# A change to a kernel

A Trainium2 kernel in raw Bass. Each change is traced through the code before it is run; then its result is given, and at the end why.

## The inputs

From the reference program:

~~~python
kernel_name = 'mk_dlrm_tower_d1_rec_r8_2b502e'
~~~

The reference program's inputs, by name, type and shape:

~~~text
r_dense_features: float32 [512, 128]
ids: int32 [512, 26]
tbl_0: float32 [12500, 128]
tbl_1: float32 [12500, 128]
tbl_2: float32 [1000, 128]
tbl_3: float32 [125000, 128]
tbl_4: float32 [1250, 128]
tbl_5: float32 [12500, 128]
tbl_6: float32 [1250, 128]
tbl_7: float32 [12500, 128]
tbl_8: float32 [1250, 128]
tbl_9: float32 [12500, 128]
tbl_10: float32 [1000, 128]
tbl_11: float32 [12500, 128]
tbl_12: float32 [1000, 128]
tbl_13: float32 [1000, 128]
tbl_14: float32 [1250, 128]
tbl_15: float32 [1000, 128]
tbl_16: float32 [1000, 128]
tbl_17: float32 [12500, 128]
tbl_18: float32 [1250, 128]
tbl_19: float32 [12500, 128]
tbl_20: float32 [1250, 128]
tbl_21: float32 [1250, 128]
tbl_22: float32 [1250, 128]
tbl_23: float32 [1250, 128]
tbl_24: float32 [1000, 128]
tbl_25: float32 [1000, 128]
W_top1: float32 [607, 512]
b_top1: float32 [512]
W_top2: float32 [512, 256]
b_top2: float32 [256]
W_top3: float32 [256, 1]
~~~

## The kernel

This version passes the check below.

~~~python
from contextlib import ExitStack
import numpy as np
import concourse.bass as bass
from concourse import mybir
F32 = mybir.dt.float32
F16 = mybir.dt.float16
BF16 = mybir.dt.bfloat16
I32 = mybir.dt.int32
ALU = mybir.AluOpType
ACT = mybir.ActivationFunctionType
P = 128
BATCH = 512
D = 128
TABLES = 26
SLOTS = TABLES + 1
SLOT_PITCH = 32
HID1, HID2 = 512, 256
TILES = BATCH // P
RESIDENT = 6
GATHERED = TABLES - RESIDENT
GROUP = 4
LOAD_GROUPS = [range(f, min(f + GROUP, GATHERED)) for f in range(0, GATHERED, GROUP)]
NG = len(LOAD_GROUPS)
T_BANKS = 5
ROWS_PER_PART = 8
MAX_RESIDENT_ROWS = 2048
LATE = 3
QUADS = 4
MATMULS = P // QUADS
CHUNK = 4
CHUNKS = MATMULS // CHUNK
PROD_BANKS = 5
PROD_W = QUADS * SLOTS
PROD_ROWS = (QUADS - 1) * SLOT_PITCH + SLOTS
HALF = (SLOTS - 1) // 2
ROW_PITCH = 40
K_ROWS = 9
K_PAIRS = K_ROWS * HALF
K_TILES = SLOTS // K_ROWS
AFTER_DENSE, AFTER_PAIRS, AFTER_LAYER1, AFTER_LAYER2 = range(4)
FILL = [[0, 1, 2, 3]] * (TILES - 2) + [[0]]
LOOKUPS = [(r, slice(0, BATCH if r < RESIDENT - LATE else BATCH - P)) for r in range(RESIDENT)]
LOOKUPS += [(r, slice(BATCH - P, BATCH)) for r in range(RESIDENT - LATE, RESIDENT)]
LATE_AFTER = {1: RESIDENT, 2: RESIDENT + 1, 3: RESIDENT + 2}
WARM_UP = 9
B1, B2, W3, ROW_ID = 0, HID1 // P, HID1 // P + HID2 // P, HID1 // P + 2 * (HID2 // P)
N_COLS = ROW_ID + ROWS_PER_PART
def build(nc, dense_t, ids, resident_ids, resident, gathered, w1_pairs, w1_dense, w2, columns, out):
    part_rows = resident[0].shape[0] // ROWS_PER_PART
    assert all(t.shape[0] == part_rows * ROWS_PER_PART <= MAX_RESIDENT_ROWS for t in resident)
    assert part_rows <= P
    with ExitStack() as ctx:
        def sb(name, shape, dt=F32):
            return ctx.enter_context(nc.sbuf_tensor(name, shape, dt))
        def sem(name):
            return ctx.enter_context(nc.semaphore(name))
        ids_sb = sb("ids_sb", [P, TILES, GATHERED], I32)
        emb = sb("emb", [P, 2, GATHERED, D])
        ident = sb("ident", [P, P])
        table = sb("table", [part_rows, RESIDENT, ROWS_PER_PART * D])
        rest = sb("rest", [part_rows, LATE, ROWS_PER_PART * D])
        low = sb("low", [part_rows, LATE, ROWS_PER_PART, D], BF16)
        ids_i = sb("ids_i", [part_rows, RESIDENT, BATCH], I32)
        ids_h = sb("ids_h", [part_rows, 2, BATCH], F16)
        mask = sb("mask", [part_rows, LATE, ROWS_PER_PART, BATCH], BF16)
        known = sb("known", [D, 1 + RESIDENT, BATCH])
        xT = sb("xT", [D, 2, MATMULS, QUADS, SLOT_PITCH])
        inter = sb("inter", [P, SLOTS, MATMULS])
        inter_s = sb("inter_s", [P, SLOTS * (ROW_PITCH + 1) + 1])
        pairs_s = sb("pairs_s", [P, K_TILES, K_PAIRS])
        pairs = sb("pairs", [P, K_TILES, P])
        w1p_sb = sb("w1p_sb", [P, K_TILES, HID1])
        w1d_sb = sb("w1d_sb", [P, 2, HID1])
        w1_sum = sb("w1_sum", [P, HID1])
        w2_sb = sb("w2_sb", [P, HID1 // P, HID2])
        col_sb = sb("col_sb", [P, N_COLS])
        h1 = sb("h1", [P, HID1 // P, P])
        h2 = sb("h2", [P, HID2 // P, P])
        first = sb("first", [1, 2])
        y_row = sb("y_row", [1, BATCH])
        bank = [ctx.enter_context(nc.psum_tensor(f"bank{i}", [P, 512], F32)) for i in range(8)]
        p_bank = bank[2:2 + PROD_BANKS]
        look_bank = [p_bank[0], p_bank[1]]
        t_bank = [p_bank[3], p_bank[4], bank[7], bank[0], bank[1]]
        pt_bank = p_bank[0:K_TILES]
        l1_bank = [bank[0], bank[1]]
        l2_bank = [p_bank[0], p_bank[1]]
        y_bank = p_bank[2]
        s_ids = sem("s_ids")
        s_idb = [sem(f"s_idb{r}") for r in range(RESIDENT)]
        s_table = [sem(f"s_table{r}") for r in range(RESIDENT)]
        s_dense = sem("s_dense")
        s_w1p = sem("s_w1p")
        s_w1d = sem("s_w1d")
        s_w2 = sem("s_w2")
        s_col = sem("s_col")
        s_gather = [[sem(f"s_gather{b}_{g}") for g in range(NG)] for b in range(2)]
        s_first = sem("s_first")
        s_zero = sem("s_zero")
        s_ident = sem("s_ident")
        s_pad = sem("s_pad")
        s_clear = sem("s_clear")
        s_w1sum = sem("s_w1sum")
        s_idh = sem("s_idh")
        s_mask = sem("s_mask")
        s_rest = sem("s_rest")
        s_low = sem("s_low")
        s_look = sem("s_look")
        s_known = sem("s_known")
        s_tr = sem("s_tr")
        s_pack = [sem(f"s_pack{g}") for g in range(NG)]
        s_pack_known = sem("s_pack_known")
        s_prod = sem("s_prod")
        s_take_dve = sem("s_take_dve")
        s_take_act = sem("s_take_act")
        s_blk = sem("s_blk")
        s_wrap = sem("s_wrap")
        s_pick_dve = sem("s_pick_dve")
        s_pick_act = sem("s_pick_act")
        s_ptr = sem("s_ptr")
        s_pair_dve = sem("s_pair_dve")
        s_pair_act = sem("s_pair_act")
        s_l1 = sem("s_l1")
        s_h1_act = sem("s_h1_act")
        s_h1_dve = sem("s_h1_dve")
        s_l2 = sem("s_l2")
        s_h2_act = sem("s_h2_act")
        s_h2_dve = sem("s_h2_dve")
        s_l3 = sem("s_l3")
        s_y = sem("s_y")
        s_out = sem("s_out")
        blocks = inter_s[:, 0:SLOTS * ROW_PITCH].rearrange("s (g f) -> s g f", f=ROW_PITCH)
        def upper_halves(words):
            return words.bitcast(BF16).rearrange("p (k d two) -> p k d two", k=ROWS_PER_PART, two=2)[:, :, :, 1]
        def by_row(words):
            return words.rearrange("p (k d) -> p k d", k=ROWS_PER_PART)
        def partners(k):
            first = (ROW_PITCH + 1) * K_ROWS * k + 1
            rows = inter_s[:, first:first + K_ROWS * (ROW_PITCH + 1)]
            return rows.rearrange("s (g f) -> s g f", g=K_ROWS)[:, :, 0:HALF]
        def picked(k):
            return pairs_s[:, k, :].rearrange("s (g f) -> s g f", g=K_ROWS)
        def slots(t, first, n):
            return xT[:, t % 2, :, :, first:first + n].rearrange("d j q f -> d q j f")
        def pack(t, g):
            n = len(LOAD_GROUPS[g])
            return (slots(t, 1 + RESIDENT + LOAD_GROUPS[g].start, n),
                    t_bank[g % T_BANKS][:, 0:n * P].rearrange("d (f q j) -> d q j f", f=n, q=QUADS))
        def take(c, q):
            rows = slice(32 * q, 32 * q + SLOTS)
            src = p_bank[c % PROD_BANKS][rows, 0:CHUNK * PROD_W].rearrange("p (j n) -> p j n", j=CHUNK)
            src = src[:, :, q * SLOTS:(q + 1) * SLOTS].rearrange("p j g -> p g j")
            return inter[rows, :, CHUNK * c:CHUNK * (c + 1)], src
        block = ctx.enter_context(nc.Block())
        @block.sync
        def _(sp):
            sp.dma_start(ids_sb[:], ids.rearrange("(t s) f -> s t f", s=P)).then_inc(s_ids, 16)
            for r in range(RESIDENT):
                if r >= 1:
                    sp.dma_start(ids_i[:, r, :], resident_ids[r].partition_broadcast(part_rows)).then_inc(s_idb[r], 16)
                sp.dma_start(table[:, r, :], resident[r].rearrange("(p k) d -> p (k d)", k=ROWS_PER_PART)
                             ).then_inc(s_table[r], 16)
            sp.dma_start(known[:, 0, :], dense_t).then_inc(s_dense, 16)
            sp.dma_start(w1d_sb[:], w1_dense.rearrange("(c p) n -> p c n", p=P)).then_inc(s_w1d, 16)
            sp.dma_start(w1p_sb[0:K_PAIRS], w1_pairs.rearrange("(k p) n -> p k n", p=K_PAIRS)).then_inc(s_w1p, 16)
            sp.dma_start(w2_sb[:], w2.rearrange("(c p) n -> p c n", p=P)).then_inc(s_w2, 16)
            sp.wait_ge(s_y, TILES)
            sp.dma_start(out.rearrange("b o -> o b"), y_row[:]).then_inc(s_out, 16)
            sp.wait_ge(s_out, 16)
        @block.gpsimd
        def _(pool):
            nc.gpsimd.memset(ident[:], 0.0).then_inc(s_zero, 1)
            pool.wait_ge(s_zero, 1)
            nc.gpsimd.affine_select(out=ident[:], in_=ident[:], compare_op=ALU.not_equal, fill=1.0, base=0,
                                    pattern=[[-1, P]], channel_multiplier=1).then_inc(s_ident, 1)
            for b in range(2):
                nc.gpsimd.memset(xT[:, b, :, :, SLOTS:SLOT_PITCH], 0.0).then_inc(s_pad, 1)
            pool.wait_ge(s_ids, 16)
            for t in range(TILES):
                for g in range(NG):
                    if t >= 2:
                        pool.wait_ge(s_tr, NG * (t - 2) + g + 1)
                    for f in LOAD_GROUPS[g]:
                        nc.gpsimd.indirect_dma_start(
                            out=emb[:, t % 2, f, :], out_offset=None, in_=gathered[f],
                            in_offset=bass.IndirectOffsetOnAxis(ap=ids_sb[:, t, f:f + 1], axis=0),
                        ).then_inc(s_gather[t % 2][g], 16)
        @block.tensor
        def _(pe):
            def look_up(n):
                r, samples = LOOKUPS[n]
                dst = look_bank[n % 2][:, 0:samples.stop - samples.start]
                if n >= 2:
                    pe.wait_ge(s_known, n - 1)
                pe.wait_ge(s_table[r], 16)
                for part in range(3):
                    if part == 1:
                        pe.wait_ge(s_rest, r + 1)
                    if part == 2:
                        pe.wait_ge(s_low, r + 1)
                    src = [upper_halves(table[:, r, :]), upper_halves(rest[:, r % LATE, :]), low[:, r % LATE]][part]
                    for k in range(ROWS_PER_PART):
                        if part == 0:
                            pe.wait_ge(s_mask, r * ROWS_PER_PART + k + 1)
                        mm = nc.tensor.matmul(dst, src[:, k, :], mask[:, r % LATE, k, samples],
                                              start=(part == 0 and k == 0),
                                              stop=(part == 2 and k == ROWS_PER_PART - 1))
                mm.then_inc(s_look, 1)
            def turn(t, g):
                if t >= 1 and g in (0, 1):
                    pe.wait_ge(s_take_dve, (t - 1) * CHUNKS + g + 4)
                    pe.wait_ge(s_take_act, (t - 1) * CHUNKS + g + 4)
                if t >= 1 and g in (3, 4):
                    pe.wait_ge((s_h1_act, s_h1_dve)[g - 3], t)
                if g >= T_BANKS:
                    pe.wait_ge(s_pack[g - T_BANKS], t + 1)
                pe.wait_ge(s_gather[t % 2][g], (t // 2 + 1) * 16 * len(LOAD_GROUPS[g]))
                for i, f in enumerate(LOAD_GROUPS[g]):
                    mm = nc.tensor.transpose(t_bank[g % T_BANKS][:, i * P:(i + 1) * P],
                                             emb[:, t % 2, f, :], ident[:])
                mm.then_inc(s_tr, 1)
            def fill(t, place):
                if t + 1 < TILES and place < len(FILL[t]):
                    turn(t + 1, FILL[t][place])
            def interact(t):
                pe.wait_ge(s_pad, 2)
                pe.wait_ge(s_pack_known, t + 1)
                for g in range(NG):
                    pe.wait_ge(s_pack[g], t + 1)
                if t >= 1:
                    pe.wait_ge(s_y, t)
                for c in range(CHUNKS):
                    if c >= PROD_BANKS:
                        pe.wait_ge(s_take_dve, t * CHUNKS + c - PROD_BANKS + 1)
                        pe.wait_ge(s_take_act, t * CHUNKS + c - PROD_BANKS + 1)
                    for i in range(CHUNK):
                        x = xT[:, t % 2, c * CHUNK + i, :, :]
                        mm = nc.tensor.matmul(p_bank[c % PROD_BANKS][0:PROD_ROWS, i * PROD_W:(i + 1) * PROD_W],
                                              x.rearrange("d q f -> d (q f)")[:, 0:PROD_ROWS], x[:, :, 0:SLOTS],
                                              start=True, stop=True)
                    mm.then_inc(s_prod, 1)
            def mlp(t):
                pe.wait_ge(s_w1sum, 1)
                pe.wait_ge(s_w1p, 16)
                def layer1(n, weights, x, last):
                    return nc.tensor.matmul(l1_bank[n // 2][:, (n % 2) * P:(n % 2 + 1) * P],
                                            weights[:, n * P:(n + 1) * P], x,
                                            start=(weights is w1_sum and n % 2 == 0), stop=last,
                                            skip_group_check=True)
                for n in range(HID1 // P):
                    layer1(n, w1_sum, known[:, 0, t * P:(t + 1) * P], False)
                fill(t, AFTER_DENSE)
                for k in range(K_TILES):
                    if k == K_TILES - 1:
                        pe.wait_ge(s_pick_dve, t + 1)
                    else:
                        pe.wait_ge(s_pick_act, t * 2 + k + 1)
                    nc.tensor.transpose(pt_bank[k][0:K_PAIRS, 0:P], pairs_s[:, k, :], ident[:]).then_inc(s_ptr, 1)
                    if k == 0:
                        fill(t, AFTER_PAIRS)
                pe.wait_ge(s_pair_act, t * 2 + 1)
                for n in range(HID1 // P):
                    layer1(n, w1p_sb[0:K_PAIRS, 0, :], pairs[0:K_PAIRS, 0, :], False)
                for n in range(HID1 // P):
                    for k in range(1, K_TILES):
                        if n == 0 and k == 1:
                            pe.wait_ge(s_pair_act, t * 2 + 2)
                        elif n == 0:
                            pe.wait_ge(s_pair_dve, t + 1)
                        mm = layer1(n, w1p_sb[0:K_PAIRS, k, :], pairs[0:K_PAIRS, k, :], k == K_TILES - 1)
                    if n % 2:
                        mm.then_inc(s_l1, 1)
                fill(t, AFTER_LAYER1)
                pe.wait_ge(s_w2, 16)
                for half in range(2):
                    pe.wait_ge((s_h1_act, s_h1_dve)[half], t + 1)
                    for m in range(HID2 // P):
                        for c in (2 * half, 2 * half + 1):
                            mm = nc.tensor.matmul(l2_bank[m][:, 0:P], w2_sb[:, c, m * P:(m + 1) * P], h1[:, c, :],
                                                  start=(c == 0), stop=(c == HID1 // P - 1))
                        if half == 1:
                            mm.then_inc(s_l2, 1)
                fill(t, AFTER_LAYER2)
                for m in range(HID2 // P):
                    pe.wait_ge((s_h2_act, s_h2_dve)[m], t + 1)
                    mm = nc.tensor.matmul(y_bank[0:1, 0:P], col_sb[:, W3 + m:W3 + m + 1], h2[:, m, :],
                                          start=(m == 0), stop=(m == HID2 // P - 1))
                mm.then_inc(s_l3, 1)
            pe.wait_ge(s_ident, 1)
            for _ in range(WARM_UP):
                nc.tensor.matmul(look_bank[1][:, 0:P], ident[:], ident[:], start=True, stop=True)
            for r in range(RESIDENT - 1):
                look_up(r)
            for g in range(NG):
                turn(0, g)
            look_up(RESIDENT - 1)
            for t in range(TILES):
                interact(t)
                mlp(t)
                if t + 1 < TILES:
                    for g in range(len(FILL[t]), NG):
                        turn(t + 1, g)
                        if t + 1 == TILES - 1 and g in LATE_AFTER:
                            look_up(LATE_AFTER[g])
        @block.vector
        def _(dve):
            def pack_group(t, g):
                dve.wait_ge(s_tr, t * NG + g + 1)
                if t >= 2:
                    dve.wait_ge(s_prod, (t - 1) * CHUNKS)
                nc.vector.tensor_copy(*pack(t, g)).then_inc(s_pack[g], 1)
            def fill(t, place):
                if t + 1 < TILES and place < len(FILL[t]):
                    pack_group(t + 1, FILL[t][place])
            nc.vector.memset(first[:], 0.0).then_inc(s_first, 1)
            nc.vector.memset(inter[:], 0.0).then_inc(s_clear, 1)
            dve.wait_ge(s_col, 16)
            for r in range(RESIDENT):
                dve.wait_ge(s_idh, r + 1)
                if r >= LATE:
                    dve.wait_ge(s_look, r - LATE + 1)
                for k in range(ROWS_PER_PART):
                    nc.vector.tensor_scalar(mask[:, r % LATE, k, :], ids_h[:, r % 2, :],
                                            col_sb[0:part_rows, ROW_ID + k:ROW_ID + k + 1], None,
                                            ALU.is_equal).then_inc(s_mask, 1)
                dve.wait_ge(s_table[r], 16)
                nc.vector.tensor_tensor(by_row(rest[:, r % LATE, :]), by_row(table[:, r, :]),
                                        upper_halves(table[:, r, :]), ALU.subtract).then_inc(s_rest, 1)
                dve.wait_ge(s_rest, r + 1)
                nc.vector.tensor_tensor(low[:, r % LATE], by_row(rest[:, r % LATE, :]),
                                        upper_halves(rest[:, r % LATE, :]), ALU.subtract).then_inc(s_low, 1)
            for g in range(0, NG, 2):
                pack_group(0, g)
            dve.wait_ge(s_w1d, 16)
            nc.vector.tensor_tensor(w1_sum[:], w1d_sb[:, 0, :], w1d_sb[:, 1, :], ALU.add).then_inc(s_w1sum, 1)
            dve.wait_ge(s_clear, 1)
            for t in range(TILES):
                for c in range(CHUNKS):
                    dve.wait_ge(s_prod, t * CHUNKS + c + 1)
                    for q in (0, 1):
                        last = nc.vector.tensor_copy(*take(c, q))
                    last.then_inc(s_take_dve, 1)
                dve.wait_ge(s_take_dve, (t + 1) * CHUNKS)
                dve.wait_ge(s_take_act, (t + 1) * CHUNKS)
                if t >= 1:
                    dve.wait_ge(s_pick_act, t * 2)
                for rows in (slice(0, K_ROWS), slice(K_ROWS, SLOTS)):
                    nc.vector.transpose(blocks[:, rows, 0:MATMULS], inter[:, rows, :]).then_inc(s_blk, 1)
                dve.wait_ge(s_blk, 2 * t + 2)
                nc.vector.tensor_copy(blocks[:, SLOTS - HALF:SLOTS, SLOTS:SLOTS + HALF],
                                      blocks[:, SLOTS - HALF:SLOTS, 0:HALF]).then_inc(s_wrap, 1)
                dve.wait_ge(s_wrap, t + 1)
                nc.vector.tensor_copy(picked(2), partners(2)).then_inc(s_pick_dve, 1)
                fill(t, AFTER_DENSE)
                dve.wait_ge(s_ptr, t * K_TILES + 3)
                nc.vector.tensor_copy(pairs[0:K_PAIRS, 2, :], pt_bank[2][0:K_PAIRS, 0:P]).then_inc(s_pair_dve, 1)
                dve.wait_ge(s_l1, t * 2 + 2)
                for n in (2, 3):
                    last = nc.vector.tensor_scalar(h1[:, n, :], l1_bank[1][:, (n - 2) * P:(n - 1) * P],
                                                   col_sb[:, B1 + n:B1 + n + 1], 0.0, ALU.add, ALU.max)
                last.then_inc(s_h1_dve, 1)
                fill(t, AFTER_LAYER1)
                dve.wait_ge(s_l2, t * 2 + 2)
                nc.vector.tensor_scalar(h2[:, 1, :], l2_bank[1][:, 0:P], col_sb[:, B2 + 1:B2 + 2], 0.0,
                                        ALU.add, ALU.max).then_inc(s_h2_dve, 1)
                if t + 1 < TILES:
                    for g in range(0, NG, 2):
                        if g not in FILL[t]:
                            pack_group(t + 1, g)
        @block.scalar
        def _(act):
            def pack_group(t, g):
                act.wait_ge(s_tr, t * NG + g + 1)
                if t >= 2:
                    act.wait_ge(s_prod, (t - 1) * CHUNKS)
                nc.scalar.copy(*pack(t, g)).then_inc(s_pack[g], 1)
            def fill(t, place):
                if t + 1 < TILES and place < len(FILL[t]):
                    pack_group(t + 1, FILL[t][place])
            def pack_known(t):
                if t >= 2:
                    act.wait_ge(s_prod, (t - 1) * CHUNKS)
                nc.scalar.copy(slots(t, 0, 1 + RESIDENT),
                               known[:, :, t * P:(t + 1) * P].rearrange("d f (q j) -> d q j f", q=QUADS)
                               ).then_inc(s_pack_known, 1)
            def keep(n):
                r, samples = LOOKUPS[n]
                act.wait_ge(s_look, n + 1)
                nc.scalar.copy(known[:, 1 + r, samples],
                               look_bank[n % 2][:, 0:samples.stop - samples.start]).then_inc(s_known, 1)
            act.dma_start(ids_i[:, 0, :], resident_ids[0].partition_broadcast(part_rows)).then_inc(s_idb[0], 16)
            act.dma_start(col_sb[:], columns).then_inc(s_col, 16)
            act.wait_ge(s_first, 1)
            nc.scalar.activation(first[0:1, 1:2], first[0:1, 0:1], ACT.Relu)
            for r in range(RESIDENT):
                act.wait_ge(s_idb[r], 16)
                if r >= 2:
                    act.wait_ge(s_mask, (r - 1) * ROWS_PER_PART)
                nc.scalar.copy(ids_h[:, r % 2, :], ids_i[:, r, :]).then_inc(s_idh, 1)
                if r >= 2:
                    keep(r - 2)
            keep(RESIDENT - 2)
            for g in range(1, NG, 2):
                pack_group(0, g)
            keep(RESIDENT - 1)
            act.wait_ge(s_known, RESIDENT)
            act.wait_ge(s_dense, 16)
            pack_known(0)
            for t in range(TILES):
                if t == 0:
                    act.wait_ge(s_clear, 1)
                else:
                    act.wait_ge(s_blk, 2 * t)
                for c in range(CHUNKS):
                    act.wait_ge(s_prod, t * CHUNKS + c + 1)
                    for q in (2, 3):
                        last = nc.scalar.copy(*take(c, q))
                    last.then_inc(s_take_act, 1)
                for k in (0, 1):
                    if k == 0:
                        act.wait_ge(s_blk, 2 * t + 1)
                    else:
                        act.wait_ge(s_wrap, t + 1)
                    nc.scalar.copy(picked(k), partners(k)).then_inc(s_pick_act, 1)
                    act.wait_ge(s_ptr, t * K_TILES + k + 1)
                    nc.scalar.copy(pairs[0:K_PAIRS, k, :], pt_bank[k][0:K_PAIRS, 0:P]).then_inc(s_pair_act, 1)
                fill(t, AFTER_PAIRS)
                act.wait_ge(s_l1, t * 2 + 1)
                for n in (0, 1):
                    last = nc.scalar.activation(h1[:, n, :], l1_bank[0][:, n * P:(n + 1) * P], ACT.Relu,
                                                bias=col_sb[:, B1 + n:B1 + n + 1])
                last.then_inc(s_h1_act, 1)
                if t + 2 < TILES:
                    pack_known(t + 1)
                act.wait_ge(s_l2, t * 2 + 1)
                nc.scalar.activation(h2[:, 0, :], l2_bank[0][:, 0:P], ACT.Relu,
                                     bias=col_sb[:, B2:B2 + 1]).then_inc(s_h2_act, 1)
                fill(t, AFTER_LAYER2)
                act.wait_ge(s_l3, t + 1)
                nc.scalar.copy(y_row[0:1, t * P:(t + 1) * P], y_bank[0:1, 0:P]).then_inc(s_y, 1)
                if t + 1 < TILES:
                    for g in range(1, NG, 2):
                        if g not in FILL[t]:
                            pack_group(t + 1, g)
                        if t + 2 == TILES and g == 1:
                            keep(LATE_AFTER[1])
                            keep(LATE_AFTER[2])
                        if t + 2 == TILES and g == 3:
                            keep(LATE_AFTER[3])
                            act.wait_ge(s_known, len(LOOKUPS))
                            pack_known(t + 1)
def kernel(**inputs):
    import concourse.bacc as bacc
    from concourse.bass_utils import run_bass_kernel_spmd
    tables = [np.asarray(inputs[f"tbl_{f}"]) for f in range(TABLES)]
    by_size = sorted(range(TABLES), key=lambda f: tables[f].shape[0])
    small = sorted(by_size[:RESIDENT])
    large = sorted(by_size[RESIDENT:])
    feature = [0] + [f + 1 for f in small + large]
    row_of = {}
    for a in range(SLOTS):
        for b in range(a + 1, SLOTS):
            row_of[a, b] = D + len(row_of)
    order = []
    for g in range(SLOTS):
        for k in range(1, HALF + 1):
            a, b = feature[g], feature[(g + k) % SLOTS]
            order.append(row_of[min(a, b), max(a, b)])
    w1 = np.asarray(inputs["W_top1"])
    last = w1.shape[0] - D
    ids = np.asarray(inputs["ids"])
    columns = [np.asarray(inputs[name]).reshape(-1, P).T for name in ("b_top1", "b_top2", "W_top3")]
    row_id = np.arange(P * ROWS_PER_PART, dtype=np.float32).reshape(P, ROWS_PER_PART)
    arrays = {
        "dense_t": np.asarray(inputs["r_dense_features"]).T,
        "ids": ids[:, large],
        "resident_ids": ids[:, small].T,
        **{f"tbl_{f}": tables[f] for f in range(TABLES)},
        "w1_pairs": w1[order],
        "w1_dense": np.concatenate([w1[:D], w1[last:]]),
        "w2": inputs["W_top2"],
        "columns": np.concatenate(columns + [row_id], axis=1),
    }
    nc = bacc.Bacc("TRN2", target_bir_lowering=False, num_devices=1)
    sent, aps = {}, {}
    for name, a in arrays.items():
        a = np.ascontiguousarray(a)
        sent[f"in_{name}"] = a
        aps[name] = nc.dram_tensor(f"in_{name}", a.shape, mybir.dt.from_np(a.dtype), kind="ExternalInput").ap()
    out = nc.dram_tensor("out_y", (BATCH, 1), F32, kind="ExternalOutput").ap()
    build(nc, aps["dense_t"], aps["ids"], aps["resident_ids"], [aps[f"tbl_{f}"] for f in small],
          [aps[f"tbl_{f}"] for f in large], aps["w1_pairs"], aps["w1_dense"], aps["w2"], aps["columns"], out)
    r = run_bass_kernel_spmd(nc, [sent], core_ids=[0])
    return r.results[0]["out_y"]
~~~

## The check

Each version is built for the chip and then run in the instruction-level simulator with its race detector on. The run must end, and the outputs must be finite and agree with the reference within bounds. A version can fail by a data race, a semaphore race, a deadlock, NaN or inf, wrong values, a read of memory that it has not written, or a refusal by the build. The simulator fills memory that was never written with NaN and refuses most reads of bytes that still belong to an earlier tile.

## Change 1, to the kernel above

~~~diff
--- before.py
+++ after.py
@@ -21,10 +21,9 @@
 GROUP = 4
 LOAD_GROUPS = [range(f, min(f + GROUP, GATHERED)) for f in range(0, GATHERED, GROUP)]
 NG = len(LOAD_GROUPS)
-T_BANKS = 5
 ROWS_PER_PART = 8
 MAX_RESIDENT_ROWS = 2048
-LATE = 3
+KEPT = 3
 QUADS = 4
 MATMULS = P // QUADS
 CHUNK = 4
@@ -38,10 +37,13 @@
 K_PAIRS = K_ROWS * HALF
 K_TILES = SLOTS // K_ROWS
 AFTER_DENSE, AFTER_PAIRS, AFTER_LAYER1, AFTER_LAYER2 = range(4)
-FILL = [[0, 1, 2, 3]] * (TILES - 2) + [[0]]
-LOOKUPS = [(r, slice(0, BATCH if r < RESIDENT - LATE else BATCH - P)) for r in range(RESIDENT)]
-LOOKUPS += [(r, slice(BATCH - P, BATCH)) for r in range(RESIDENT - LATE, RESIDENT)]
-LATE_AFTER = {1: RESIDENT, 2: RESIDENT + 1, 3: RESIDENT + 2}
+FILL = [[[0], [1], [2], [3, 4]]] * (TILES - 2) + [[[0], [1], [2], []]]
+LOOKUPS = [(0, 0, 4), (1, 0, 4), (2, 0, 4), (3, 0, 3), (4, 0, 3), (5, 0, 2),
+           (5, 2, 3), (3, 3, 4), (4, 3, 4), (5, 3, 4)]
+EARLY_GROUPS = {2: [0, 1, 2, 3], 3: [4]}
+AT_END = {0: 6, 1: 7}
+BEFORE_GROUP = {3: 8, 4: 9}
+LOOK_COLS = 3
 WARM_UP = 9
 B1, B2, W3, ROW_ID = 0, HID1 // P, HID1 // P + HID2 // P, HID1 // P + 2 * (HID2 // P)
 N_COLS = ROW_ID + ROWS_PER_PART
@@ -58,11 +60,11 @@
         emb = sb("emb", [P, 2, GATHERED, D])
         ident = sb("ident", [P, P])
         table = sb("table", [part_rows, RESIDENT, ROWS_PER_PART * D])
-        rest = sb("rest", [part_rows, LATE, ROWS_PER_PART * D])
-        low = sb("low", [part_rows, LATE, ROWS_PER_PART, D], BF16)
+        rest = sb("rest", [part_rows, KEPT, ROWS_PER_PART * D])
+        low = sb("low", [part_rows, KEPT, ROWS_PER_PART, D], BF16)
         ids_i = sb("ids_i", [part_rows, RESIDENT, BATCH], I32)
         ids_h = sb("ids_h", [part_rows, 2, BATCH], F16)
-        mask = sb("mask", [part_rows, LATE, ROWS_PER_PART, BATCH], BF16)
+        mask = sb("mask", [part_rows, KEPT, ROWS_PER_PART, BATCH], BF16)
         known = sb("known", [D, 1 + RESIDENT, BATCH])
         xT = sb("xT", [D, 2, MATMULS, QUADS, SLOT_PITCH])
         inter = sb("inter", [P, SLOTS, MATMULS])
@@ -80,12 +82,11 @@
         y_row = sb("y_row", [1, BATCH])
         bank = [ctx.enter_context(nc.psum_tensor(f"bank{i}", [P, 512], F32)) for i in range(8)]
         p_bank = bank[2:2 + PROD_BANKS]
-        look_bank = [p_bank[0], p_bank[1]]
         t_bank = [p_bank[3], p_bank[4], bank[7], bank[0], bank[1]]
         pt_bank = p_bank[0:K_TILES]
         l1_bank = [bank[0], bank[1]]
         l2_bank = [p_bank[0], p_bank[1]]
-        y_bank = p_bank[2]
+        y_bank = late_bank = p_bank[2]
         s_ids = sem("s_ids")
         s_idb = [sem(f"s_idb{r}") for r in range(RESIDENT)]
         s_table = [sem(f"s_table{r}") for r in range(RESIDENT)]
@@ -109,6 +110,7 @@
         s_known = sem("s_known")
         s_tr = sem("s_tr")
         s_pack = [sem(f"s_pack{g}") for g in range(NG)]
+        s_pack_end = sem("s_pack_end")
         s_pack_known = sem("s_pack_known")
         s_prod = sem("s_prod")
         s_take_dve = sem("s_take_dve")
@@ -142,10 +144,19 @@
             return pairs_s[:, k, :].rearrange("s (g f) -> s g f", g=K_ROWS)
         def slots(t, first, n):
             return xT[:, t % 2, :, :, first:first + n].rearrange("d j q f -> d q j f")
-        def pack(t, g):
+        def pack(t, g, half=None):
             n = len(LOAD_GROUPS[g])
-            return (slots(t, 1 + RESIDENT + LOAD_GROUPS[g].start, n),
-                    t_bank[g % T_BANKS][:, 0:n * P].rearrange("d (f q j) -> d q j f", f=n, q=QUADS))
+            js = slice(0, MATMULS) if half is None else slice(half * MATMULS // 2, (half + 1) * MATMULS // 2)
+            return (slots(t, 1 + RESIDENT + LOAD_GROUPS[g].start, n)[:, :, js, :],
+                    t_bank[g][:, 0:n * P].rearrange("d (f q j) -> d q j f", f=n, q=QUADS)[:, :, js, :])
+        def look_dst(n):
+            first, end = LOOKUPS[n][1:]
+            if n < RESIDENT:
+                return p_bank[n % 2][:, 0:(end - first) * P]
+            place = 1 + n % LOOK_COLS
+            return late_bank[:, place * P:(place + 1) * P]
+        def lookups_before(t):
+            return RESIDENT + sum(t > u for u in AT_END) + (len(BEFORE_GROUP) if t == TILES - 1 else 0)
         def take(c, q):
             rows = slice(32 * q, 32 * q + SLOTS)
             src = p_bank[c % PROD_BANKS][rows, 0:CHUNK * PROD_W].rearrange("p (j n) -> p j n", j=CHUNK)
@@ -188,9 +199,11 @@
         @block.tensor
         def _(pe):
             def look_up(n):
-                r, samples = LOOKUPS[n]
-                dst = look_bank[n % 2][:, 0:samples.stop - samples.start]
-                if n >= 2:
+                r, first, end = LOOKUPS[n]
+                samples = slice(first * P, end * P)
+                if n >= RESIDENT + LOOK_COLS:
+                    pe.wait_ge(s_known, n - LOOK_COLS + 1)
+                elif 2 <= n < RESIDENT:
                     pe.wait_ge(s_known, n - 1)
                 pe.wait_ge(s_table[r], 16)
                 for part in range(3):
@@ -198,11 +211,11 @@
                         pe.wait_ge(s_rest, r + 1)
                     if part == 2:
                         pe.wait_ge(s_low, r + 1)
-                    src = [upper_halves(table[:, r, :]), upper_halves(rest[:, r % LATE, :]), low[:, r % LATE]][part]
+                    src = [upper_halves(table[:, r, :]), upper_halves(rest[:, r % KEPT, :]), low[:, r % KEPT]][part]
                     for k in range(ROWS_PER_PART):
                         if part == 0:
                             pe.wait_ge(s_mask, r * ROWS_PER_PART + k + 1)
-                        mm = nc.tensor.matmul(dst, src[:, k, :], mask[:, r % LATE, k, samples],
+                        mm = nc.tensor.matmul(look_dst(n), src[:, k, :], mask[:, r % KEPT, k, samples],
                                               start=(part == 0 and k == 0),
                                               stop=(part == 2 and k == ROWS_PER_PART - 1))
                 mm.then_inc(s_look, 1)
@@ -212,24 +225,25 @@
                     pe.wait_ge(s_take_act, (t - 1) * CHUNKS + g + 4)
                 if t >= 1 and g in (3, 4):
                     pe.wait_ge((s_h1_act, s_h1_dve)[g - 3], t)
-                if g >= T_BANKS:
-                    pe.wait_ge(s_pack[g - T_BANKS], t + 1)
                 pe.wait_ge(s_gather[t % 2][g], (t // 2 + 1) * 16 * len(LOAD_GROUPS[g]))
                 for i, f in enumerate(LOAD_GROUPS[g]):
-                    mm = nc.tensor.transpose(t_bank[g % T_BANKS][:, i * P:(i + 1) * P],
+                    mm = nc.tensor.transpose(t_bank[g][:, i * P:(i + 1) * P],
                                              emb[:, t % 2, f, :], ident[:])
                 mm.then_inc(s_tr, 1)
             def fill(t, place):
-                if t + 1 < TILES and place < len(FILL[t]):
-                    turn(t + 1, FILL[t][place])
+                for g in FILL[t][place] if t + 1 < TILES else ():
+                    turn(t + 1, g)
             def interact(t):
                 pe.wait_ge(s_pad, 2)
-                pe.wait_ge(s_pack_known, t + 1)
+                pe.wait_ge(s_pack_known, t + 2)
                 for g in range(NG):
                     pe.wait_ge(s_pack[g], t + 1)
-                if t >= 1:
-                    pe.wait_ge(s_y, t)
                 for c in range(CHUNKS):
+                    if c == CHUNKS // 2:
+                        pe.wait_ge(s_pack_end, t + 1)
+                    if c == 2 and t >= 1:
+                        pe.wait_ge(s_y, t)
+                        pe.wait_ge(s_known, lookups_before(t))
                     if c >= PROD_BANKS:
                         pe.wait_ge(s_take_dve, t * CHUNKS + c - PROD_BANKS + 1)
                         pe.wait_ge(s_take_act, t * CHUNKS + c - PROD_BANKS + 1)
@@ -288,49 +302,48 @@
                 mm.then_inc(s_l3, 1)
             pe.wait_ge(s_ident, 1)
             for _ in range(WARM_UP):
-                nc.tensor.matmul(look_bank[1][:, 0:P], ident[:], ident[:], start=True, stop=True)
-            for r in range(RESIDENT - 1):
+                nc.tensor.matmul(p_bank[1][:, 0:P], ident[:], ident[:], start=True, stop=True)
+            for r in range(RESIDENT):
                 look_up(r)
-            for g in range(NG):
-                turn(0, g)
-            look_up(RESIDENT - 1)
+                for g in EARLY_GROUPS.get(r, ()):
+                    turn(0, g)
             for t in range(TILES):
                 interact(t)
                 mlp(t)
-                if t + 1 < TILES:
-                    for g in range(len(FILL[t]), NG):
+                if t + 2 == TILES:
+                    for g in range(3, NG):
+                        look_up(BEFORE_GROUP[g])
                         turn(t + 1, g)
-                        if t + 1 == TILES - 1 and g in LATE_AFTER:
-                            look_up(LATE_AFTER[g])
+                elif t + 1 < TILES:
+                    look_up(AT_END[t])
         @block.vector
         def _(dve):
             def pack_group(t, g):
                 dve.wait_ge(s_tr, t * NG + g + 1)
                 if t >= 2:
                     dve.wait_ge(s_prod, (t - 1) * CHUNKS)
-                nc.vector.tensor_copy(*pack(t, g)).then_inc(s_pack[g], 1)
+                nc.vector.tensor_copy(*pack(t, g, 0 if g == NG - 1 else None)).then_inc(s_pack[g], 1)
             def fill(t, place):
-                if t + 1 < TILES and place < len(FILL[t]):
-                    pack_group(t + 1, FILL[t][place])
+                for g in FILL[t][place] if t + 1 < TILES else ():
+                    if g % 2 == 0:
+                        pack_group(t + 1, g)
             nc.vector.memset(first[:], 0.0).then_inc(s_first, 1)
             nc.vector.memset(inter[:], 0.0).then_inc(s_clear, 1)
             dve.wait_ge(s_col, 16)
             for r in range(RESIDENT):
                 dve.wait_ge(s_idh, r + 1)
-                if r >= LATE:
-                    dve.wait_ge(s_look, r - LATE + 1)
+                if r >= KEPT:
+                    dve.wait_ge(s_look, r - KEPT + 1)
                 for k in range(ROWS_PER_PART):
-                    nc.vector.tensor_scalar(mask[:, r % LATE, k, :], ids_h[:, r % 2, :],
+                    nc.vector.tensor_scalar(mask[:, r % KEPT, k, :], ids_h[:, r % 2, :],
                                             col_sb[0:part_rows, ROW_ID + k:ROW_ID + k + 1], None,
                                             ALU.is_equal).then_inc(s_mask, 1)
                 dve.wait_ge(s_table[r], 16)
-                nc.vector.tensor_tensor(by_row(rest[:, r % LATE, :]), by_row(table[:, r, :]),
+                nc.vector.tensor_tensor(by_row(rest[:, r % KEPT, :]), by_row(table[:, r, :]),
                                         upper_halves(table[:, r, :]), ALU.subtract).then_inc(s_rest, 1)
                 dve.wait_ge(s_rest, r + 1)
-                nc.vector.tensor_tensor(low[:, r % LATE], by_row(rest[:, r % LATE, :]),
-                                        upper_halves(rest[:, r % LATE, :]), ALU.subtract).then_inc(s_low, 1)
-            for g in range(0, NG, 2):
-                pack_group(0, g)
+                nc.vector.tensor_tensor(low[:, r % KEPT], by_row(rest[:, r % KEPT, :]),
+                                        upper_halves(rest[:, r % KEPT, :]), ALU.subtract).then_inc(s_low, 1)
             dve.wait_ge(s_w1d, 16)
             nc.vector.tensor_tensor(w1_sum[:], w1d_sb[:, 0, :], w1d_sb[:, 1, :], ALU.add).then_inc(s_w1sum, 1)
             dve.wait_ge(s_clear, 1)
@@ -363,31 +376,34 @@
                 dve.wait_ge(s_l2, t * 2 + 2)
                 nc.vector.tensor_scalar(h2[:, 1, :], l2_bank[1][:, 0:P], col_sb[:, B2 + 1:B2 + 2], 0.0,
                                         ALU.add, ALU.max).then_inc(s_h2_dve, 1)
-                if t + 1 < TILES:
-                    for g in range(0, NG, 2):
-                        if g not in FILL[t]:
-                            pack_group(t + 1, g)
+                fill(t, AFTER_LAYER2)
+                if t + 2 == TILES:
+                    pack_group(t + 1, NG - 1)
         @block.scalar
         def _(act):
             def pack_group(t, g):
                 act.wait_ge(s_tr, t * NG + g + 1)
                 if t >= 2:
                     act.wait_ge(s_prod, (t - 1) * CHUNKS)
-                nc.scalar.copy(*pack(t, g)).then_inc(s_pack[g], 1)
+                if g == NG - 1:
+                    nc.scalar.copy(*pack(t, g, 1)).then_inc(s_pack_end, 1)
+                else:
+                    nc.scalar.copy(*pack(t, g)).then_inc(s_pack[g], 1)
             def fill(t, place):
-                if t + 1 < TILES and place < len(FILL[t]):
-                    pack_group(t + 1, FILL[t][place])
-            def pack_known(t):
+                for g in FILL[t][place] if t + 1 < TILES else ():
+                    if g % 2 == 1 or g == NG - 1:
+                        pack_group(t + 1, g)
+            def pack_known(t, n):
+                act.wait_ge(s_known, RESIDENT - 1 if t == 0 else lookups_before(t))
                 if t >= 2:
                     act.wait_ge(s_prod, (t - 1) * CHUNKS)
-                nc.scalar.copy(slots(t, 0, 1 + RESIDENT),
-                               known[:, :, t * P:(t + 1) * P].rearrange("d f (q j) -> d q j f", q=QUADS)
+                nc.scalar.copy(slots(t, 0, n),
+                               known[:, 0:n, t * P:(t + 1) * P].rearrange("d f (q j) -> d q j f", q=QUADS)
                                ).then_inc(s_pack_known, 1)
             def keep(n):
-                r, samples = LOOKUPS[n]
+                r, first, end = LOOKUPS[n]
                 act.wait_ge(s_look, n + 1)
-                nc.scalar.copy(known[:, 1 + r, samples],
-                               look_bank[n % 2][:, 0:samples.stop - samples.start]).then_inc(s_known, 1)
+                nc.scalar.copy(known[:, 1 + r, first * P:end * P], look_dst(n)).then_inc(s_known, 1)
             act.dma_start(ids_i[:, 0, :], resident_ids[0].partition_broadcast(part_rows)).then_inc(s_idb[0], 16)
             act.dma_start(col_sb[:], columns).then_inc(s_col, 16)
             act.wait_ge(s_first, 1)
@@ -397,15 +413,21 @@
                 if r >= 2:
                     act.wait_ge(s_mask, (r - 1) * ROWS_PER_PART)
                 nc.scalar.copy(ids_h[:, r % 2, :], ids_i[:, r, :]).then_inc(s_idh, 1)
-                if r >= 2:
+                if 2 <= r < RESIDENT - 1:
                     keep(r - 2)
-            keep(RESIDENT - 2)
-            for g in range(1, NG, 2):
-                pack_group(0, g)
+            for r in range(RESIDENT - 3, RESIDENT - 1):
+                for g in EARLY_GROUPS.get(r - 1, ()):
+                    act.wait_ge(s_tr, g + 1)
+                    nc.scalar.copy(*pack(0, g, 0 if g == NG - 1 else None)).then_inc(s_pack[g], 1)
+                    if g == NG - 1:
+                        nc.scalar.copy(*pack(0, g, 1)).then_inc(s_pack_end, 1)
+                keep(r)
+            act.wait_ge(s_dense, 16)
+            pack_known(0, RESIDENT)
+            act.wait_ge(s_look, RESIDENT)
+            nc.scalar.copy(slots(0, RESIDENT, 1), look_dst(RESIDENT - 1)[:, 0:P].rearrange(
+                "d (f q j) -> d q j f", f=1, q=QUADS)).then_inc(s_pack_known, 1)
             keep(RESIDENT - 1)
-            act.wait_ge(s_known, RESIDENT)
-            act.wait_ge(s_dense, 16)
-            pack_known(0)
             for t in range(TILES):
                 if t == 0:
                     act.wait_ge(s_clear, 1)
@@ -431,24 +453,21 @@
                                                 bias=col_sb[:, B1 + n:B1 + n + 1])
                 last.then_inc(s_h1_act, 1)
                 if t + 2 < TILES:
-                    pack_known(t + 1)
+                    pack_known(t + 1, 1 + RESIDENT)
                 act.wait_ge(s_l2, t * 2 + 1)
                 nc.scalar.activation(h2[:, 0, :], l2_bank[0][:, 0:P], ACT.Relu,
                                      bias=col_sb[:, B2:B2 + 1]).then_inc(s_h2_act, 1)
                 fill(t, AFTER_LAYER2)
                 act.wait_ge(s_l3, t + 1)
                 nc.scalar.copy(y_row[0:1, t * P:(t + 1) * P], y_bank[0:1, 0:P]).then_inc(s_y, 1)
-                if t + 1 < TILES:
-                    for g in range(1, NG, 2):
-                        if g not in FILL[t]:
-                            pack_group(t + 1, g)
-                        if t + 2 == TILES and g == 1:
-                            keep(LATE_AFTER[1])
-                            keep(LATE_AFTER[2])
-                        if t + 2 == TILES and g == 3:
-                            keep(LATE_AFTER[3])
-                            act.wait_ge(s_known, len(LOOKUPS))
-                            pack_known(t + 1)
+                if t + 2 == TILES:
+                    keep(BEFORE_GROUP[3])
+                    pack_group(t + 1, 3)
+                    keep(BEFORE_GROUP[4])
+                    pack_known(t + 1, 1 + RESIDENT)
+                    pack_group(t + 1, 4)
+                elif t + 1 < TILES:
+                    keep(AT_END[t])
 def kernel(**inputs):
     import concourse.bacc as bacc
     from concourse.bass_utils import run_bass_kernel_spmd
~~~

### Trace

1. Hunks in order.
- Constants: `T_BANKS` goes, `LATE` becomes `KEPT`, `FILL` holds lists of groups, `LOOKUPS` has ten (r, first, end) entries, and `EARLY_GROUPS`, `AT_END`, `BEFORE_GROUP`, `LOOK_COLS` are new.
- `look_bank` goes; `late_bank` is p_bank[2], shared with `y_bank`.
- `s_pack_end` is new; `pack` takes a half; `look_dst` and `lookups_before` are new.
- PE: `look_up` waits, `turn`, `fill`, `interact` waits, prologue order, tile end.
- DVE: group 4 first half, prologue packs removed, tile end.
- ACT: group 4 second half, `pack_known(t, n)`, prologue, tile end.

2. Constants. GATHERED=20, GROUP=4, so NG=5. `t_bank[g]` has five entries: bank5, bank6, bank7, bank0, bank1. Dropping the `g >= T_BANKS` wait loses nothing, since it never fired. Sample coverage: r0–r2 cover 0–4; r3 and r4 cover 0–3 then 3–4; r5 covers 0–2, 2–3, 3–4. Complete.

3. Prologue PE: lookups 0, 1, 2; turn(0, 0..3); lookup 3; turn(0,4); lookups 4, 5. Lookups use p_bank[n%2] = bank2/bank3; turns use banks 5, 6, 7, 0, 1. No bank shared. Lookup n waits `s_known >= n-1`, so lookup 5 needs 4 keeps. Warm-up in bank3 precedes lookup 1 on PE, in order.

4. Prologue ACT. Loop r=0..5: idh(r); keep(r-2) for r=2, 3, 4 gives keep 0, 1, 2. At r=5 idh waits mask 32. Then r=3: EARLY_GROUPS[2]: groups 0–3, each with `s_tr`, then keep(3); r=4: group 4, both halves, keep(4). Can it block? idh(5) needs mask for r=3, which needs s_look>=1; fine. Lookup 3 needs known 2; lookup 4 needs known 3 (keep 0–2); lookup 5 needs known 4 (keep 3). DVE mask r=5 needs look 3. keep(3) needs look 4, ahead of which PE runs turns 0–3, gated on gathers only. No cycle. s_idh(4) waits mask 24, r=2, no lookup. Fine.

5. `pack_known(0, 6)`: waits known >= 5, so keeps 0–4 (known slots 1–5), plus dense. It writes slots 0..5. Slot 6 comes straight from look_dst(5) = bank3 columns 0–127, after look 6. Expression: `[:,0:P].rearrange("d (f q j) -> d q j f", f=1)` matches slots(0,6,1), shape d,4,32,1. Same order (q j) as the known form. s_pack_known is then 2. Does keep(5), reading bank3, race with interact(0) writing bank3 (p_bank[1]) at chunk 1? interact(0) waits s_pack_known >= 2 and s_pack. The slot copy precedes keep(5), but the wait does not cover keep(5). Chunk c=1 writes p_bank[1], that is bank3, while keep(5) reads bank3 columns 0–255. The lines for c: `if c == 2 and t >= 1` waits known only for t>=1; c>=5 waits for take. At t=0, c=1, does anything order it after keep(5)? s_pack_known >= 2 comes from the copy just before keep(5) on ACT. PE chunk 1 follows chunk 0 (four matmuls). Nothing waits for s_known 6 on PE before c=1.

6. Could another wait cover it? s_pack[0..4] come from earlier ACT copies. s_pad is Pool. At c=0 no take wait. The s_take_act wait at c=5 is too late. So keep(5) (ACT read of bank3, quadrants 0–3) and chunk 1's matmul (PE write of partitions 0–122 of bank3) are unordered. lookups_before(0) = 6 is evaluated only under t>=1. The prior kernel had `act.wait_ge(s_known, RESIDENT)` before pack_known(0), and that wait went. The Trainium skill's PSUM page says any two engines on one bank × quadrant must be kept apart by semaphores; address disjointness does not help, and here the bytes overlap as well (columns 0–255 against 0–431).

7. Does program order on ACT help? keep(5) waits `s_look >= 6`, already true, then reads. The s_pack_known increment fires when the copy before it completes; PE then starts chunk 0, four matmuls, and chunk 1, while keep(5) starts as soon as the copy finishes. The values may even come out right, but no semaphore edge exists. A detector working from semaphore edges would find the pair.

8. Interact(1..3), `s_pack_known >= t+2`: the counts are 2, 3, 4, 5 after tiles 0..3, so each is met exactly. pack_known(1), in tile 0 after h1, waits lookups_before(1)=6+1=7: t>u for u=0 gives one. Keep(6) runs at the end of tile 0 on ACT (`keep(AT_END[0])`), but pack_known(t+1) with t=0 is earlier in ACT's own stream, so 7 would need a keep behind it. Check: `sum(t > u for u in AT_END)`, AT_END keys {0,1}; t=1 gives 1>0 true, so 7. At that point s_known = 6 (keeps 0–5).

9. Are there other increments of s_known? Only `keep`. The ACT order at t=0: takes, picks, fill, h1, `pack_known(1, 7)` waiting known >= 7, then h2, y, keep(6). keep(6) is the only source of the seventh increment and sits behind the wait. That would be self-deadlock: `act.wait_ge(s_known, ... lookups_before(t))` is called with t+1=1. Recheck the call: `pack_known(t + 1, 1 + RESIDENT)` under `t + 2 < TILES`, so t=0 gives pack_known(1) and the argument inside is t=1; the body uses `RESIDENT - 1 if t == 0 else lookups_before(t)`. Confirmed: `sum(t > u ...)` with t=1 counts u=0.10. The rest of the chain: pack_known(2) in tile 1 would want 8, with keep(7) also behind it, the same shape. pack_known(3) is called after keep(9), and lookups_before(3) = 6+2+2 = 10 is met there. PE side: after mlp(0) needs s_h2_act, which ACT issues after the blocked wait, so PE stops at layer 3 of tile 0 on `s_h2_act >= 1`, lookup 6 is never reached, and s_y never reaches 4. No other engine supplies s_known.

11. Remaining places. FILL[0] covers groups 0–4 and the two halves of group 4 have separate owners, s_pack[4] on DVE and s_pack_end on ACT; the halves split j at 16, and interact waits s_pack_end at c=4, j=16, which fits. s_pack[4] for tile 0 comes from ACT, later from DVE, ordered through PE. late_bank columns for n=6..9: places 1, 2, 3, 1, so 128 to 511, clear of y columns 0–127. PSUM bits: each lookup there uses start after the earlier group closed; lookup 9 waits known 7. Its neighbours share bank4 with keep(8), ACT reading columns 384–511, while lookup 9 may write columns 128–255. That is a second possible bank conflict, unreached.

12. Weighing. The self-wait of ACT in tile 0 holds on every schedule: 6 increments against a wait for 7. The unordered bank3 pair in steps 5–7 comes earlier in the run, but its reporting depends on the detector and on timing, as the copy of 256 columns may finish during chunk 0. The forecast is a hang, with the bank3 race as the main alternative.

Verdict before the run: it deadlocks (chance of passing: 3 in 100).

### Result

The version failed with a data race.

~~~text
PsumBankConflict: PSUM bank conflict (core 0): PE WRITE(bank3) and the earlier Activation READ(bank3) both use PSUM bank 3, partitions 0-31, and nothing orders them: the earlier instruction is Activation instruction #23 and engine PE is only synchronized with Activation instructions through #22.
Prior Instruction I-1495 : ACT TensorCopy wait:S[s_look]>=6 out=[dt.float32@known_set+3072:[[3584, 128], [1, 256]]] in=[dt.float32@bank3_set:[[512, 128], [1, 256]]]  update:S[s_known]++1
Current Instruction I-593 :  PE Matmult out=[dt.float32@bank3_set:[[512, 123], [1, 108]]] in=[dt.float32@xT_set+512:[[8192, 128], [32, 4], [1, 27]], dt.float32@xT_set+512:[[8192, 128], [1, 123]]] start_tensor_calc=True stop_tensor_calc=True tile_size=(128, 128) tile_position=(0, 0) 
Prior Instruction Traceback:
  File 
~~~

## Trying a fix

Steps 5 and 6 found it: Activation #23 is keep(5), reading bank3's 256 columns; the matmul writing 108 is chunk 1, synchronized only through #22. PE needs s_known at 6. Unordered accesses also threaten bank4 (lookups) and bank1 (halves); step 9's impossible wait needs mending.

~~~diff
--- before.py
+++ after.py
@@ -202,6 +202,7 @@
                 r, first, end = LOOKUPS[n]
                 samples = slice(first * P, end * P)
-                if n >= RESIDENT + LOOK_COLS:
-                    pe.wait_ge(s_known, n - LOOK_COLS + 1)
+                if n >= RESIDENT:
+                    pe.wait_ge(s_y, min(n - RESIDENT + 1, TILES - 1))
+                    pe.wait_ge(s_known, n)
                 elif 2 <= n < RESIDENT:
                     pe.wait_ge(s_known, n - 1)
@@ -240,4 +241,6 @@
                     pe.wait_ge(s_pack[g], t + 1)
                 for c in range(CHUNKS):
+                    if c == 1:
+                        pe.wait_ge(s_known, RESIDENT)
                     if c == CHUNKS // 2:
                         pe.wait_ge(s_pack_end, t + 1)
@@ -387,4 +390,5 @@
                     act.wait_ge(s_prod, (t - 1) * CHUNKS)
                 if g == NG - 1:
+                    act.wait_ge(s_pack[g], t + 1)
                     nc.scalar.copy(*pack(t, g, 1)).then_inc(s_pack_end, 1)
                 else:
@@ -395,5 +399,5 @@
                         pack_group(t + 1, g)
             def pack_known(t, n):
-                act.wait_ge(s_known, RESIDENT - 1 if t == 0 else lookups_before(t))
+                act.wait_ge(s_known, lookups_before(t) - (t + 1 < TILES))
                 if t >= 2:
                     act.wait_ge(s_prod, (t - 1) * CHUNKS)
~~~

Chunk 1 now follows keep(5). pack_known waits for 5, 6, 7 and 10 keeps, each earlier in ACT's stream. Late lookups wait for s_y at 1, 2, 3, 3 and for keep(n-1), so bank4 is read before it is rewritten. ACT's half of group 4 follows DVE's, which needs nothing later from ACT. The new waits form no visible cycle; an overlooked bank sharing is the remaining risk. Chance of passing: 85 in 100.

The patched version passed the check.

The run confirms that the four edits together pass; the patched version was not run on a chip. No edit was tested alone. The `c == 1` wait cures the reported pair by a real edge. Given up: from tile 1 ACT's half of group 4 no longer overlaps DVE's, late lookups wait for the y copy, and lookup 9 no longer runs beside `keep(8)`. No further place shows.

## Why change 1 failed

The rule, from the message and the Trainium skill's PSUM page: two engines on one bank and quadrant must be ordered, whichever bytes they touch. In the original, `keep(RESIDENT - 1)` and `act.wait_ge(s_known, RESIDENT)` preceded `pack_known(0)`, so `s_pack_known` put PE behind the read.

On a chip an overlap in time raises `PSUM_COLLISION` and mostly corrupts the read; without it the matmul could still overwrite columns before they are read. Whether the timing meets is not run.

The trace in hindsight. Steps 5 to 7 reach the cause. Step 12 ranks it wrongly: "its reporting depends on the detector and on timing". The pair sits in chunk 1 of tile 0, before ACT meets the self-wait after layer 1, and the detector works from ordering.

The hang of steps 8 and 9 follows from the code (7 wanted, 6 given), but no run reached it. The patched version asks for 6 in `pack_known(1)` and 7 in `pack_known(2)`. Step 8 also misplaces the counts 2, 3, 4, 5 of `s_pack_known`: they are due before tiles 0 to 3, not "after" them. Under change 1 they are not "met exactly" either, since the count would stay at 2 behind the blocked `pack_known(1)`.

Step 11 is right that late_bank is "clear of y columns 0–127", but disjoint columns do not make it safe. The rule is per bank and quadrant: lookup 6 writes bank4 with no wait for the ACT copy out of `y_bank`. The step also passes the split of group 4, though from tile 1 on DVE and ACT both read bank1, unordered. No run showed either. The patched version orders both, and lookup 9 behind `keep(8)`, the pair that step 11 did notice.

To carry over. When one engine's access to a bank is moved behind the increment that released another engine's access, check that the other engine's first access to that bank in a shared quadrant is ordered after it, in the first trip too. Rank an unordered pair by where it stands in the run, not by whether its timing looks lucky.
